# A change to a kernel

A Trainium2 kernel in raw Bass. Each change is traced through the code before it is run; then its result is given, and at the end why.

## The inputs

From the reference program:

~~~python
kernel_name = 'mk_adj_preln_d4_adj_512_a4b08d'
~~~

The reference program's inputs, by name, type and shape:

~~~text
x: float32 [2708, 512]
adj: float32 [2708, 2708]
L0_gnn_W: float32 [512, 512]
L0_gnn_a: float32 [1024, 1]
L0_gnn_wtrans: float32 [1024, 512]
L1_gnn_W: float32 [512, 512]
L1_gnn_a1: float32 [64, 8]
L1_gnn_a2: float32 [64, 8]
L1_gnn_a_ln: float32 [64]
L1_gnn_b_ln: float32 [64]
L2_gnn_W: float32 [512, 512]
L3_gnn_weight: float32 [512, 512]
L3_gnn_bias: float32 [512]
L3_gnn_node_w: float32 [512, 1]
L3_gnn_edge_w: float32 [512, 512]
~~~

## The kernel

This version passes the check below. Parts that the changes do not touch are left out, as marked.

~~~python
import math
from contextlib import ExitStack
import concourse.bass as bass
from concourse import mybir
F32 = mybir.dt.float32
F16 = mybir.dt.float16
BF16 = mybir.dt.bfloat16
F8 = mybir.dt.float8e5
U32 = mybir.dt.uint32
ALU = mybir.AluOpType
ACT = mybir.ActivationFunctionType
AXX = mybir.AxisListType.X
RMAX = bass.bass_isa.ReduceOp.max
RADD = bass.bass_isa.ReduceOp.add
P = 128
N = 2708
T = -(-N // P)
NP = T * P
LAST = N - (T - 1) * P
D = 512
KC = D // P
H = 8
DH = D // H
IB = T // 2
BW = 2 * P
BIG = 1e30
CLAMP = 1e28
WS = 64.0
# ... lines 29 to 35 left out
def ds(start, size):
    return bass.ds(start, size)
# ... lines 38 to 40 left out
class Kit:
    def __init__(self, nc, stack, prefix):
        self.nc, self.stack, self.prefix, self.semaphores = nc, stack, prefix, []
    def sb(self, name, shape, dt=F32, side=None):
        return self.stack.enter_context(self.nc.sbuf_tensor(f"{self.prefix}_{name}", [P] + list(shape), dt, side=side))
    def ps(self, name, shape, dt=F32):
        return self.stack.enter_context(self.nc.psum_tensor(f"{self.prefix}_{name}", [P] + list(shape), dt))
    def sems(self, names):
        made = [self.nc.alloc_semaphore(f"{self.prefix}_{n}") for n in names.split()]
        self.semaphores += made
        return made
# ... lines 52 to 54 left out
def flat(ap):
    return ap.rearrange("p o d -> p (o d)")
# ... lines 57 to 89 left out
    for first, stop in zip(cuts, cuts[1:]):
# ... lines 91 to 108 left out
        last = pe.matmul(out, a_lo[:, k, :], b_hi[:, k, columns], start=False, stop=(k == KC - 1), skip_group_check=True)
# ... lines 110 to 130 left out
    def scale(self, out, a, s1, op0=ALU.mult, s2=None, op1=ALU.bypass):
# ... lines 132 to 183 left out
    for n, (out, function, of, scale) in enumerate(questions):
        act.wait_ge(asked, n + 1)
        act.activation(out, of, function, scale=scale).then_inc(answered, 1)
def setup(nc, dram, keep):
    with ExitStack() as stack:
        kit = Kit(nc, stack, "setup")
        (loaded, made) = kit.sems("loaded made")
        with nc.Block() as block:
# ... lines 192 to 200 left out
            def _(pool):
                pool.memset(keep["ones16"][:], 1.0).then_inc(made, 1)
                pool.wait_ge(made, 2)
        kit.close()
def prep0(nc, dram, keep):
    with ExitStack() as stack:
        kit = Kit(nc, stack, "p0")
        x_all, h = kit.sb("x_all", [T, D]), kit.sb("h", [2, D])
        hT_hi, hT_lo = kit.sb("hT_hi", [2, KC, P], F16), kit.sb("hT_lo", [2, KC, P], F16)
        w = kit.sb("w", [2, KC, D])
        w_hi, w_lo = kit.sb("w_hi", [2, KC, D], F16), kit.sb("w_lo", [2, KC, D], F16)
        wa = kit.sb("wa", [KC, 2])
        wa_hi, wa_lo = kit.sb("wa_hi", [KC, 2], F16), kit.sb("wa_lo", [KC, 2], F16)
        wo = kit.sb("wo", [2, 2, D], F16)
        wd_hi, wd_lo = kit.sb("wd_hi", [KC, 2 * H], F16), kit.sb("wd_lo", [KC, 2 * H], F16)
        wt, avec = kit.sb("wt", [KC, D]), kit.sb("avec", [KC, 2])
        stats, mv = kit.sb("stats", [2, 6]), kit.sb("mv", [2, 2])
        std, rstd, nmr = kit.sb("std", [2]), kit.sb("rstd", [2]), kit.sb("nmr", [2])
        ugT = kit.sb("ugT", [P])
        tp = kit.ps("tp", [2, KC, P])
        main = kit.ps("main", [2, 2 * D])
# ... lines 222 to 227 stand in the diff
        x_in = kit.sems(" ".join(f"x_in{c}" for c in range(len(CHUNKS))))
        s = dict(zip("stats mv var std rstd nmr".split(),
                     kit.sems("stats mv var std rstd nmr")))
        w_in = kit.sems("w_in0 w_in1")
        (ext_made, top_made, shift_made, ug_link, v_in, voff_made) = kit.sems("ext_made top_made shift_made ug_link v_in voff_made")
        (w_hi_made, w_lo_made, wa_hi_made, wa_lo_made, gate, a_in, wa_made, wa_copied, h_ready, tp_ready, hi_ready, lo_done, prod_done, z_hi_done,
         z_lo_done, uv_done, uvt_ready, uvt_copied, rows_out, hsum_made, zero_made, hs_ready, hs_hi, hs_lo, cs_ready, cd_made) = kit.sems(
            "w_hi_made w_lo_made wa_hi_made wa_lo_made gate a_in wa_made wa_copied h_ready tp_ready hi_ready lo_done prod_done z_hi_done "
            "z_lo_done uv_done uvt_ready uvt_copied rows_out hsum_made zero_made hs_ready hs_hi hs_lo cs_ready cd_made")
        w1 = wt
        a12, a12s, prod = (w[:, i // 2, 2 * (i % 2):2 * (i % 2) + 2].rearrange("p k (h e) -> p (k h) e", e=DH) for i in range(3))
        wprod = [w[:, 1, n, :].rearrange("p (h e) -> p h e", e=DH) for n in range(2)]
        aln, bln = w[:, 1, 2, 0:DH], w[:, 1, 2, DH:2 * DH]
        wsum, wd = (w[:, 1, 3, n * P:n * P + KC * c].rearrange("p (k h) -> p k h", k=KC) for n, c in ((0, H), (1, 2 * H)))
        o_out = kit.sems("o_out0 o_out1")
        (w1_in, a12_in, ln_link, w1_hi_made, w1_lo_made, d_out) = kit.sems("w1_in a12_in ln_link w1_hi_made w1_lo_made d_out")
        x_t = tiles(dram["x0"])
        with nc.Block() as block:
            @block.sync
            def _(sp):
                for ring in (lo_done, prod_done, z_lo_done, uv_done, hsum_made):
                    sp.sem_inc(ring, 2)
# ... lines 250 to 261 left out
                sp.dma_start(aln, dram["aln"].broadcast_to([P, DH])).then_inc(a12_in, 16)
                sp.dma_start(bln, dram["bln"].broadcast_to([P, DH])).then_inc(a12_in, 16)
# ... lines 264 to 270 left out
                for i, part in enumerate((wd_hi, wd_lo)):
                    sp.dma_start(dram["w1s"][i].rearrange("p (k n) -> p k n", n=NX1)[:, :, D:NX1], part[:]).then_inc(d_out, 16)
# ... lines 273 to 279 left out
            def _(act):
                def normalise(t, b):
# ... lines 282 to 284 left out
                    act.activation(h[:, b, :], flat(x_all[:, ds(t, 1), :]), ACT.Relu,
                                   bias=nmr[:, b:b + 1], scale=rstd[:, b:b + 1]).then_inc(h_ready, 1)
                def high(t, b):
                    act.wait_ge(tp_ready, done(t))
                    act.wait_ge(prod_done, free(t))
# ... lines 290 to 296 stand in the diff
                def weights_1(k):
                    act.wait_ge(ln_link, CENTRED[k])
                    if k >= 2:
                        act.wait_ge(o_out[k % 2], 16 * (k // 2))
                    act.activation(wo[:, k % 2, 0], w1[:, k], ACT.Copy, scale=WS).then_inc(w1_hi_made, 1)
                act.sem_inc(tp_ready, 2)
# ... lines 303 to 306 left out
                act.activation(hT_hi[:, 0], tp[:, 1], ACT.Copy).then_inc(hs_hi, 1)
# ... lines 308 to 365 left out
            def _(dve):
                def rest(c):
                    dve.wait_ge(w_hi_made, c + 1)
                    dve.scalar_tensor_tensor(w_lo[:, c], w[:, c], WS, w_hi[:, c], ALU.mult, ALU.subtract).then_inc(w_lo_made, 1)
                def weights_a():
# ... lines 371 to 373 left out
                    dve.tensor_scalar(wa_hi[:], wa[:], WS, None, ALU.mult).then_inc(wa_hi_made, 1)
                    dve.wait_ge(wa_hi_made, 1)
                    dve.scalar_tensor_tensor(wa_lo[:], wa[:], WS, wa_hi[:], ALU.mult, ALU.subtract).then_inc(wa_lo_made, 1)
# ... lines 377 to 399 left out
                def rest_1(k):
# ... lines 401 to 403 left out
                    dve.scalar_tensor_tensor(wo[:, k % 2, 1], w1[:, k], WS, wo[:, k % 2, 0], ALU.mult, ALU.subtract).then_inc(w1_lo_made, 1)
                def dots_split():
                    then(dve.tensor_scalar(wd_hi[:], wd, WS, None, ALU.mult))
                    dve.scalar_tensor_tensor(wd_lo[:], wd, WS, wd_hi[:], ALU.mult, ALU.subtract).then_inc(w1_lo_made, 1)
                def several(*acts):
                    return lambda: [act() for act in acts]
                def split(t, b):
                    dve.wait_ge(hi_ready, t + 1)
                    dve.tensor_tensor(hT_lo[:, b], tp[:, b], hT_hi[:, b], ALU.subtract).then_inc(lo_done, 1)
                def dots(t, b):
                    dve.wait_ge(prod_done, done(t))
# ... lines 415 to 421 stand in the diff
                         (4, lambda t, b: shift(dve, t, b, mv, std, rstd, nmr, h_ready, s, gate)), (0, low),
                         before=[(-3, lambda: rest(0)), (-1, lambda: rest(1)), (-1, weights_a), (2, bias_products), (4, several(lambda: centre(0), lambda: centre(1))),
                                 (6, several(lambda: centre(2), lambda: centre(3))), (8, lambda: dot_columns(0)),
                                 (10, several(lambda: dot_columns(1), lambda: rest_1(0))), (12, several(lambda: dot_columns(2), lambda: rest_1(1))),
                                 (14, lambda: dot_columns(3)), (17, lambda: rest_1(2)), (18, several(lambda: rest_1(3), dots_split))] + [(t0 - 6, lambda c=c: here(c)) for c, (t0, n) in enumerate(CHUNKS)])
                dve.wait_ge(uv_done, done(T - 1))
                dve.wait_ge(voff_made, 1)
                dve.tensor_tensor(ext[:, 0], uv[:, 1], voff[:], ALU.add)
                dve.scalar_tensor_tensor(ext[:, 1], uv[:, 1], -1.0, voff[:], ALU.mult, ALU.add).then_inc(ext_made, 1)
                dve.wait_ge(ext_made, 1)
                dve.tensor_reduce(top[:], ext[:], AXX, ALU.max).then_inc(top_made, 1)
                dve.tensor_copy(ug[:, 0], uv[:, 0]).then_inc(ug_link, 1)
                dve.wait_ge(hs_hi, 1)
                dve.tensor_tensor(hT_lo[:, 0], tp[:, 1], hT_hi[:, 0], ALU.subtract).then_inc(hs_lo, 1)
                dve.wait_ge(shift_made, 1)
                dve.tensor_scalar(ext[:, 0], uv[:, 0], vshift[:, 0:1], None, ALU.add).then_inc(ug_link, 1)
                dve.tensor_scalar(ext[:, 1], uv[:, 0], vshift[:, 1:2], None, ALU.subtract).then_inc(ug_link, 1)
# ... lines 439 to 441 left out
                dve.scalar_tensor_tensor(ug[:, 1:3], uv[:, 0:1].broadcast_to([P, 2, T]), 0.2, ext[:], ALU.mult, ALU.subtract).then_inc(ug_link, 1)
# ... lines 443 to 445 left out
                dve.tensor_scalar(cd[:], main[:, 0, D:2 * D], 1.0 / (WS * N), None, ALU.mult).then_inc(cd_made, 1)
                dve.wait_ge(cd_made, 1)
                dve.scalar_tensor_tensor(cd[:], main[:, 0, 0:D], 1.0 / (WS * N), cd[:], ALU.mult, ALU.subtract).then_inc(cd_made, 1)
        kit.close()
def attention0(nc, dram, keep):
# ... lines 451 to 456 stand in the diff
        at8_pairs = keep["at16"][:].rearrange("p h t c -> p (h t c)")[:, 0:T * P].rearrange("p (h t c) -> p h t c", h=2, c=P)
        x_first = keep["x_first"]
        mv1, sd1 = kit.sb("mv1", [2, 8]), kit.sb("sd1", [3, 2])
        ug_row, one = kit.sb("ug_row", [2, 3, BW]), kit.sb("one", [1])
        u_row, g_row = ug_row[:, :, 0], ug_row[:, :, 1:3]
# ... lines 462 to 487 stand in the diff
            @block.sync
            def _(sp):
                def load_u(ib):
# ... lines 491 to 495 left out
                def load_mask(ib, half):
# ... lines 497 to 501 left out
                    else:
                        sp.dma_start(at32[:, 1, 0:HJ - 1], dram["adjT"][ib, :, HJ:T - 1, :]).then_inc(at_in[1], 16)
                        for r0 in COPIES:
                            sp.dma_start(at32[r0:r0 + LAST, 1, HJ - 1], dram["adjT"][ib, 0:LAST, T - 1, :]).then_inc(at_in[1], 16)
# ... lines 506 to 512 left out
                def store_x(ib):
                    sp.wait_ge(x_made, ib + 1)
# ... lines 515 to 517 left out
                sp.wait_ge(blank_made, 1)
                load_mask(0, 1)
                sp.wait_ge(v_made, 3)
                for r0 in COPIES[1:]:
# ... lines 522 to 528 stand in the diff
                        load_u(ib + 1)
                    load_x(max(ib - 1, 0)) if ib != 1 else None
                    if not more:
                        sp.dma_start(x_first.rearrange("p (q d) -> p q d", q=2), x_blocks("x1")[0]).then_inc(x1_in, 16)
# ... lines 533 to 535 left out
                    else:
                        store_mask(ib, 1)
                        sp.dma_start(keep["w1"][1], dram["w1s"][1]).then_inc(w1_in, 16)
                        for half in range(2):
                            sp.wait_ge(at8_out[half], 16 * IB)
# ... lines 541 to 545 left out
                        load_mask(ib + 1, 1)
                load_x(IB - 1)
                store_x(IB - 1)
            @block.gpsimd
# ... lines 550 to 558 stand in the diff
            @block.scalar
            def _(act):
                def relu(m):
                    ib, j = divmod(m, T)
                    if j == 0:
                        act.wait_ge(u_in[ib % 2], 16 * (ib // 2 + 1))
                    if m == T - 1:
                        act.wait_ge(v_packed, 96)
                    if m >= RR:
                        act.wait_ge(sc_made, m - RR + 1)
                    act.activation(r[:, m % RR, :], u_row[:, ib % 2, :], ACT.Relu, bias=keep["v08"][:, j:j + 1],
                                   scale=0.8).then_inc(r_made, 1)
                def exp(m):
# ... lines 572 to 575 left out
                    act.activation(e[:, m % RE, 0], sc[:, m % RS, 0], ACT.Exp, bias=keep["v02"][:, j:j + 1])
                    act.activation(e[:, m % RE, 1], sc[:, m % RS, 1], ACT.Exp, bias=negv[:, j:j + 1], scale=-1.0).then_inc(e_made, 1)
                def high(m):
                    act.wait_ge(pm_made, m + 1)
                    if m >= RP:
                        act.wait_ge(p_used, m - RP + 1)
                    act.activation(p_hi[:, m % RP], pm[:, m % RM], ACT.Copy).then_inc(hi_made, 1)
# ... lines 583 to 589 left out
                def convert_tile(m):
                    ib, j = divmod(m, T)
                    half, part = divmod(j, HJ)
                    if part == 0:
# ... lines 594 to 596 left out
                    if j < T - 1:
                        last = act.activation(at8[:, half, part], at32[:, half, part], ACT.Copy, saturate=False)
                    else:
                        act.wait_ge(blank_made, 1)
                        last = act.activation(at8[0:64, half, part], at32[0:64, half, part], ACT.Copy, scale=shrink[0:64, 0:1], saturate=False)
                    if part == HJ - 1:
                        last.then_inc(at8_ready[half], 1)
                def minus(ib, q):
                    n = 2 * ib + q
                    act.wait_ge(rden_made, ib + 1)
                    if ib > 0:
# ... lines 608 to 614 stand in the diff
                act.wait_ge(set_up, 1)
                act.activation(den[:, 0, 0:1], one[:], ACT.Exp)
                act.wait_ge(v_made, 3)
                for m in range(3):
                    relu(m)
                exp(0)
                for m in range(UNITS):
# ... lines 622 to 628 left out
                    if ib == IB - 1 and j == 9:
                        act.wait_ge(x1_link, 3)
                        act.activation(sd1[:, 0], sd1[:, 0], ACT.Sqrt).then_inc(x1_root, 1)
                    if ib == IB - 1 and j in (12, 13):
                        act.wait_ge(x1_link, 5)
                        q = j - 12
                        act.activation(x_first[:, q * D:(q + 1) * D], x_first[:, q * D:(q + 1) * D], ACT.Relu, bias=sd1[:, 2, q:q + 1],
# ... lines 636 to 645 stand in the diff
                def scores(m):
                    ib, j = divmod(m, T)
                    if j == 0:
                        dve.wait_ge(u_in[ib % 2], 16 * (ib // 2 + 1))
# ... lines 650 to 654 left out
                def mask(m):
                    ib, j = divmod(m, T)
                    half, part = divmod(j, HJ)
                    if part == 0:
# ... lines 659 to 663 left out
                    dve.scalar_tensor_tensor(pm[:, m % RM], e[:, m % RE], TOP,
                                             at32[:, half, part, :].unsqueeze(1).broadcast_to([P, 2, BW]), ALU.min, ALU.mult).then_inc(pm_made, 1)
                def low(m):
                    dve.wait_ge(hi_made, m + 1)
                    if m >= RP:
                        dve.wait_ge(p_used, m - RP + 1)
                    if m % T < T - 1:
                        dve.tensor_tensor(p_lo[:, m % RP], pm[:, m % RM], p_hi[:, m % RP], ALU.subtract).then_inc(lo_made, 1)
                    else:
                        low = p_hi[COPIES[2]:P, m % RP]
                        dve.tensor_tensor(low, pm[COPIES[2]:P, m % RM], low, ALU.subtract).then_inc(lo_made, 1)
# ... lines 675 to 683 stand in the diff
                                             sums, ALU.mult, ALU.add).then_inc(den_made, 1)
                    dve.wait_ge(den_made, ib + 1)
                    dve.reciprocal(den[:], den[:]).then_inc(rden_made, 1)
                def evacuate(ib, q):
                    n = 2 * ib + q
                    dve.wait_ge(rden_made, ib + 1)
                    dve.wait_ge(acc_made, n + 1)
# ... lines 691 to 699 stand in the diff
                    dve.wait_ge(iso_made, 2 * ib + 2)
                    dve.scalar_tensor_tensor(x[:], y[:], -1.0, x[:], ALU.max, ALU.add).then_inc(plus_made, 1)
                def finish(ib):
                    dve.wait_ge(plus_made, ib + 1)
                    dve.wait_ge(elu_made, ib + 1)
                    dve.scalar_tensor_tensor(x[:], o[:], 1.0, x[:], ALU.min, ALU.add).then_inc(x_made, 1)
# ... lines 706 to 725 left out
                dve.tensor_scalar(keep["v08"][:], uv[:, 1, :], 0.8, None, ALU.mult).then_inc(v_made, 1)
                dve.tensor_scalar(keep["v02"][:], uv[:, 1, :], 0.2, math.log(TOP), ALU.mult, ALU.add).then_inc(v_made, 1)
                dve.tensor_scalar(negv[:], uv[:, 1, :], -0.2, math.log(TOP), ALU.mult, ALU.add).then_inc(v_made, 1)
                scores(0)
                scores(1)
                for m in range(UNITS):
# ... lines 732 to 735 left out
                    if m > 0:
                        low(m - 1)
                    if ib > 0:
                        if j == DEN_AT:
# ... lines 740 to 745 stand in the diff
                            plus(ib - 1)
                        if j == FINISH_AT:
                            finish(ib - 1)
                    if ib + 1 == IB:
                        first_rows(j)
# ... lines 751 to 802 stand in the diff
                    order += [(ib, j, q) for j in range(2, T) for q in range(2)]
                for ib, j, q in order:
                    products(ib, j, q)
        kit.close()
def prep1(nc, dram, keep):
    with ExitStack() as stack:
        kit = Kit(nc, stack, "p1")
        x_all, h = kit.sb("x_all", [T, D]), kit.sb("h", [2, D])
        hT_hi, hT_lo = kit.sb("hT_hi", [2, KC, P], F16), kit.sb("hT_lo", [2, KC, P], F16)
        NX = D + 2 * H
        w_hi, w_lo = (part.rearrange("p (k n) -> p k n", n=NX) for part in keep["w1"])
# ... lines 814 to 818 left out
        w2, w2_hi, w2_lo = kit.sb("w2", [KC, D]), kit.sb("w2_hi", [KC, D], F16), kit.sb("w2_lo", [KC, D], F16)
# ... lines 820 to 828 left out
        main = kit.ps("main", [2, D])
        small = kit.ps("small", [2, 256])
        r, f2, d1, d2, nv = (keep[n] for n in ("r1", "f2", "d1", "d2", "nv"))
        x_in = kit.sems(" ".join(f"x_in{c}" for c in range(len(CH))))
        s = dict(zip("stats mv var std rstd nmr".split(), kit.sems("stats mv var std rstd nmr")))
        c_stored = kit.sems("c_stored0 c_stored1")
        (gate, ln_in, at_in, c_copied, v_in, link, h_ready, tp_ready, hi_ready, lo_done, prod_done, c_made, sq_made, ss_done,
         dots_done, sd_need, sd_made, g_made, g_all, e_need, e_made, up_ready, upt_made, upt_copied,
         rows_out, w2_in, w2_hi_made, w2_lo_made, w2_out, iso_turned, iso_copied, iso_out, iso_in) = kit.sems(
# ... lines 838 to 840 left out
        with nc.Block() as block:
            @block.sync
            def _(sp):
                for ring in (lo_done, prod_done, c_made, sq_made, ss_done, dots_done):
                    sp.sem_inc(ring, 2)
                for stored in c_stored:
                    sp.sem_inc(stored, 16)
                for ring in tuple(s.values()) + (h_ready,):
                    sp.sem_inc(ring, 2)
                for n_c, (t0, n) in enumerate(CH):
                    if t0 + n == T:
                        sp.wait_ge(x1_out, 16 * IB)
                    sp.dma_start(x_all[:, t0:t0 + n, :], x_t[:, t0:t0 + n, :]).then_inc(x_in[n_c], 16)
                sp.dma_start(valid[:], dram["valid"]).then_inc(v_in, 16)
                sp.dma_start(keep["aln"][:], dram["aln"].broadcast_to([P, DH])).then_inc(ln_in, 16)
                sp.dma_start(keep["bln"][:], dram["bln"].broadcast_to([P, DH])).then_inc(ln_in, 16)
                sp.dma_start(w2[:], dram["w2"].rearrange("(k p) n -> p k n", p=P)).then_inc(w2_in, 16)
                sp.wait_ge(iso_copied, 1)
                sp.dma_start(dram["isos"], isoT[0:T, :].bitcast(F16)).then_inc(iso_out, 16)
# ... lines 860 to 866 left out
                sp.wait_ge(at_in, 16 * IB)
# ... lines 868 to 879 left out
            def _(act):
                def normalise(t, b):
# ... lines 882 to 885 left out
                    act.activation(h[:, b, :], flat(x_all[:, ds(t, 1), :]), ACT.Relu,
                                   bias=nmr[:, b:b + 1], scale=rstd[:, b:b + 1]).then_inc(h_ready, 1)
# ... lines 888 to 1014 left out
LS = 2048.0
# ... lines 1016 to 1020 left out
def attention1(nc, dram, keep):
    with ExitStack() as stack:
        kit = Kit(nc, stack, "m1")
# ... lines 1024 to 1027 left out
        HT, WIDE = T // 2, T // 2 * P
# ... lines 1029 to 1049 left out
        nvs, vrow, minus, ones32 = kit.sb("nvs", [H, T]), kit.sb("vrow", [DH]), kit.sb("minus", [1]), kit.sb("ones32", [P])
        aln, bln, iso = keep["aln"], keep["bln"], keep["iso"]
        yo, den = kit.sb("yo", [2, HT, DH]), kit.sb("den", [HT])
        acc, column = kit.ps("acc", [2, 3, 512]), kit.ps("column", [2, 512])
# ... lines 1054 to 1067 left out
        def part(k, hf):
            return slice(hf * HT, (hf + 1) * HT) if k == 0 else slice(0, T)
# ... lines 1070 to 1081 left out
        with nc.Block() as block:
# ... lines 1083 to 1180 left out
            def _(dve):
# ... lines 1182 to 1204 left out
                def shrink(g):
# ... lines 1206 to 1415 left out
            def _(pe):
                def products(g, ch, n, ring):
# ... lines 1418 to 1420 left out
                    for t in range(HT):
                        to = acc[:, g % 2, t // 4, (t % 4) * P + n * DH:(t % 4) * P + (n + 1) * DH]
                        for j in range(nj):
                            mask = ring[:, q % RB, j, t * P:(t + 1) * P]
                            pe.matmul(to, mask, of[:, j0 + j, n, 0], start=(n == 0 and ch == 0 and j == 0 and t % 4 == 0), stop=False,
                                      skip_group_check=True)
                            last = pe.matmul(to, mask, of[:, j0 + j, n, 1], start=False, stop=(ch == NC - 1 and j == nj - 1),
                                             skip_group_check=True)
# ... lines 1429 to 1460 left out
def midpoint_factors(ch, sm, ss, v, factor):
    den, nn, rr, t1, t2, ln, ee, un, xn, th = (v[:, i, :] for i in range(10))
# ... lines 1463 to 1524 left out
def midpoint2(nc, dram, keep):
    with ExitStack() as stack:
        kit = Kit(nc, stack, "m2")
        HJ, EA = T // 2, 12
# ... lines 1529 to 1547 left out
        main = kit.ps("main", [2, D])
        small = kit.ps("small", [2, 512])
        hi, lo = tp[:].rearrange("p b k c -> p b (k c)"), main
# ... lines 1551 to 1567 left out
        both = lambda d: slice(2 * d, 2 * d + 2)
# ... lines 1569 to 1582 left out
        with nc.Block() as block:
# ... lines 1584 to 1610 left out
            def _(pe):
# ... lines 1612 to 1668 left out
                def first():
# ... lines 1670 to 1683 left out
            def _(act):
# ... lines 1685 to 1726 left out
                def first():
# ... lines 1728 to 1761 left out
            def _(dve):
# ... lines 1763 to 1829 left out
                def first():
# ... lines 1831 to 1880 left out
def prep3(nc, dram, keep):
    with ExitStack() as stack:
        kit = Kit(nc, stack, "p3")
# ... lines 1884 to 1894 left out
        main = kit.ps("main", [2, D])
# ... lines 1896 to 1904 left out
        with nc.Block() as block:
# ... lines 1906 to 1916 left out
            def _(act):
                def normalise(t, b):
                    act.wait_ge(s["nmr"], t + 1)
                    act.wait_ge(tp_ready, free(t))
                    act.activation(h[:, b, :], flat(x_all[:, ds(t, 1), :]), ACT.Relu,
                                   bias=nmr[:, b:b + 1], scale=rstd[:, b:b + 1]).then_inc(h_ready, 1)
# ... lines 1923 to 1965 left out
            def _(dve):
# ... lines 1967 to 1979 left out
                def low(t, b):
# ... lines 1981 to 1992 left out
def attention3(nc, dram, keep):
    with ExitStack() as stack:
        kit = Kit(nc, stack, "m3")
        CW, SB, RL, RX = 512, 3, 3, 3
        low = nc.dram_tensor("low3", (T, P, (T - 1) * P), F32).ap()
        rows = lambda t: LAST if t == T - 1 else P
        first = lambda t: t * P
# ... lines 2000 to 2011 left out
        x, bias = kit.sb("x", [RX, D]), kit.sb("bias", [D])
        valid, ne, one = kit.sb("valid", [T]), kit.sb("ne", [T]), kit.sb("one", [4, 1])
# ... lines 2014 to 2016 left out
        acc = kit.ps("acc", [2, D])
# ... lines 2018 to 2081 left out
        with nc.Block() as block:
# ... lines 2083 to 2147 left out
            def _(pe):
# ... lines 2149 to 2173 left out
                def sums(t):
                    pe.wait_ge(hil_made, t)
                    pe.wait_ge(lol_made, t)
                    r = rows(t)
                    for k in range(t):
                        pe.matmul(total[0:r], wT_hi[:, t % 2, k, 0:r], keep["ones16"][:, 0:1], start=(k == 0), stop=False,
                                  skip_group_check=True)
                        last = pe.matmul(total[0:r], wT_lo[:, t % 2, k, 0:r], keep["ones16"][:, 0:1], start=False, stop=(k == t - 1),
                                         skip_group_check=True)
                    last.then_inc(rsum_made, 1)
# ... lines 2184 to 2229 left out
            def _(dve):
# ... lines 2231 to 2303 left out
                def subtract(t):
# ... lines 2305 to 2338 left out
                    dve.tensor_scalar(valid[:], keep["iso"][:], -1.0, 1.0, ALU.mult, ALU.add).then_inc(v_link, 1)
# ... lines 2340 to 2379 left out
            def _(act):
# ... lines 2381 to 2392 left out
                def evacuate(t, c):
                    n0, n = EC[t][c]
                    q = BASE[t] + c
                    act.wait_ge(tt_made, q + 1)
                    last = None
                    if pieces(t, c):
                        lo, hi = beyond(t, c)
                        slot = SLOT[t, c]
                        before = writes(slot, earlier(t, c))
                        if before:
                            act.wait_ge(l_out[slot], before)
                        last = act.activation(lw[:, slot, 0:hi - lo], sc[:, q % SB, lo - n0:hi - n0], ACT.Copy)
                    if c == 0 and t + 1 < T:
                        r = rows(t + 1)
                        if t >= 1:
                            act.wait_ge(lou_made, t)
                            if t >= 2:
                                act.wait_ge(lol_made, t - 1)
                        last = act.activation(em[:, (t + 1) % 2, t, 0:r], sc[:, q % SB, P:P + r], ACT.Copy)
                    if last is not None:
                        last.then_inc(sc_used, 1)
                def exp_upper(t):
                    r, b, n0 = rows(t), t % 2, first(t)
                    act.wait_ge(nm_made, t + 1)
                    act.activation(emf[0:r, b, n0:N], emf[0:r, b, n0:N], ACT.Exp, bias=nm[0:r, b, :], accum_out=rs[0:r, b, :]).then_inc(expu_made, 1)
# ... lines 2418 to 2424 left out
                    act.activation(w_hi[0:r, n0:N], emf[0:r, b, n0:N], ACT.Copy).then_inc(hiu_made, 1)
                def exp_lower(t):
# ... lines 2427 to 2430 left out
                    if t >= 2:
                        act.wait_ge(acc_made, t - 1)
                    act.activation(wT_hi[:, b, 0:t, 0:r], lower(t), ACT.Copy).then_inc(hil_made, 1)
                def move(t, g):
# ... lines 2435 to 2437 left out
                    if g == 0 and t >= 2:
                        act.wait_ge(acc_made, t - 1)
                    act.activation(wT_hi[:, t % 2, j0:j0 + nj, 0:r], tw[:, 0, 0:nj, 0:r], ACT.Copy).then_inc(wt_hi, 1)
                act.sem_inc(am_made, 1)
# ... lines 2442 to 2462 left out
def build(nc, dram):
    dram = dram | {"w1s": nc.dram_tensor("w1s", (2, P, KC * (D + 2 * H)), F16).ap(),
                   "w2s": nc.dram_tensor("w2s", (2, P, KC, D), F16).ap(),
                   "at8": nc.dram_tensor("at8", (P, T, NP // 2), F16).ap(), "rows3": nc.dram_tensor("rows3", (3 * T, P), F32).ap(), "isos": nc.dram_tensor("isos", (T, P // 2), F16).ap()}
    with ExitStack() as stack:
        kit = Kit(nc, stack, "keep")
        keep = {"ident": kit.sb("ident", [P]), "ident16": kit.sb("ident16", [P], F16),
                "ones16": kit.sb("ones16", [P], F16), "iso": kit.sb("iso", [T]), "factor": kit.sb("factor", [T]),
                "ab": kit.sb("ab", [2 * H])}
        setup(nc, dram, keep)
        edge = ExitStack()
        kit_edge = Kit(nc, edge, "edge")
        keep["x_first"] = kit_edge.sb("x_first", [2 * D], side="right")[:]
# ... lines 2476 to 2482 stand in the diff
            keep["at16"] = kit_edge.sb("at16", [2, T // 2, BW], F16, side="right")
            keep["w1"] = [keep["at16"][:, half].rearrange("p t c -> p (t c)")[:, 0:KC * (D + 2 * H)] for half in range(2)]
            attention0(nc, dram, keep)
        with ExitStack() as layer:
            kit = Kit(nc, layer, "keep1")
            keep |= {n: kit.sb(n, [H, T]) for n in ("r1", "f2", "d1", "d2", "nv")}
            keep |= {"c": kit.sb("c", [3, T, DH]), "at8": kit.sb("at8", [T, NP // 2], F16),
                     "aln": kit.sb("aln", [DH]), "bln": kit.sb("bln", [DH])}
# ... lines 2491 to 2494 left out
            keep["x_all"] = kit_right.sb("x_all", [T, D], side="right")
            attention1(nc, dram, keep)
        with right:
            keep["rel"] = kit_right.sb("rel", [T, D], side="right")
            keep |= {"ss": kit_right.sb("ss", [2, T], side="right"), "sm": kit_right.sb("sm", [3, T], side="right")}
# ... lines 2500 to 2550 left out
~~~

## The check

Each version is built for the chip and then run in the instruction-level simulator with its race detector on. The run must end, and the outputs must be finite and agree with the reference within bounds. A version can fail by a data race, a semaphore race, a deadlock, NaN or inf, wrong values, a read of memory that it has not written, or a refusal by the build. The simulator fills memory that was never written with NaN and refuses most reads of bytes that still belong to an earlier tile. The race detector takes semaphore waits and drains, with what follows from them, as order. Queue order serves between TensorE's matmuls and transposes, except in the row-tile case below; on another engine it does not order a compute instruction's write after an earlier compute instruction's read, whatever the distance. It also counts as data races, when nothing orders them, two engines on one PSUM bank and 32-partition quadrant, reads included; two matmuls from different row tiles of one tiling mode into one bank and quadrant; and two Pool instructions in which different Q7 cores both read or both write the same 16 partitions, the cores being counted from each operand's start partition. A wait on an engine's compute instruction covers its earlier compute instructions. Most reads of SBUF or PSUM bytes last written under another tensor's name are refused, padding included.

## Change 1, to the kernel above

~~~diff
--- before.py
+++ after.py
@@ -222,6 +222,8 @@
         small = kit.ps("small", [2, 256])
         NX1, CENTRED = D + 2 * H, (5, 7, 9, 11)
         z_hi, z_lo, uv, cd = keep["z_hi"], keep["z_lo"], keep["uv"], keep["cd"]
+        of_tile = lambda z, t: z[:, ds(t, 1), :, 0:D].rearrange("p o s d -> p (o s) d")
+        signs = lambda b: main[:, b, :].rearrange("p (s d) -> p s d", s=2)
         hsum, ones32 = kit.sb("hsum", [D]), kit.sb("ones32", [P])
         ug, ext, top, vshift = kit.sb("ug", [3, T]), kit.sb("ext", [2, T]), kit.sb("top", [2]), kit.sb("vshift", [2])
         voff = kit.sb("voff", [T])
@@ -290,7 +292,7 @@
                     act.activation(hT_hi[:, b], tp[:, b], ACT.Copy).then_inc(hi_ready, 1)
                 def finish(t, b):
                     act.wait_ge(prod_done, done(t))
-                    act.activation(flat(z_hi[:, ds(t, 1), :]), main[:, b, :], ACT.Copy, scale=1 / WS).then_inc(z_hi_done, 1)
+                    act.activation(of_tile(z_hi, t), signs(b), ACT.Copy, scale=1 / WS).then_inc(z_hi_done, 1)
                 def weights(c):
                     act.wait_ge(w_in[c], 16)
                     act.activation(w_hi[:, c], w[:, c], ACT.Copy, scale=WS).then_inc(w_hi_made, 1)
@@ -415,7 +417,7 @@
                     dve.tensor_scalar(uv[:, :, ds(t, 1)], small[:, b, 0:2].unsqueeze(2), 1 / WS, None, ALU.mult).then_inc(uv_done, 1)
                 def low(t, b):
                     dve.wait_ge(z_hi_done, t + 1)
-                    dve.scalar_tensor_tensor(flat(z_lo[:, ds(t, 1), :]), main[:, b, :], 1 / WS, flat(z_hi[:, ds(t, 1), :]),
+                    dve.scalar_tensor_tensor(of_tile(z_lo, t), signs(b), 1 / WS, of_tile(z_hi, t),
                                              ALU.mult, ALU.subtract).then_inc(z_lo_done, 1)
                 here = lambda c: dve.wait_ge(x_in[c], 16)
                 pipeline(dve, (0, dots), (2, split), (5, lambda t, b: moments(dve, t, b, x_all, stats, mv, std, s, gate)),
@@ -451,6 +453,7 @@
     with ExitStack() as stack:
         kit = Kit(nc, stack, "m0")
         HJ, UNITS, TOP = T // 2, IB * T, 2.0 ** 15
+        CA = D - DH
         RR, RS, RE, RM, RP = 2, 3, 2, 3, 5
         at32 = kit.sb("at32", [2, HJ, BW])
         at8 = keep["at16"][:].rearrange("p h t c -> p (h t c)")[:, 0:T * P].bitcast(F8).rearrange("p (h t c) -> p h t c", h=2, c=BW)
@@ -462,26 +465,27 @@
         negv, cd = kit.sb("negv", [T]), keep["cd"]
         r, sc, e, pm = kit.sb("r", [RR, BW]), kit.sb("sc", [RS, 2, BW]), kit.sb("e", [RE, 2, BW]), kit.sb("pm", [RM, 2, BW])
         p_hi, p_lo = kit.sb("p_hi", [RP, 2, BW], F16), kit.sb("p_lo", [RP, 2, BW], F16)
-        ones_packed, shrink = kit.sb("ones_packed", [1], F16), kit.sb("shrink", [1])
+        shrink = kit.sb("shrink", [1])
         COPIES = (0, 32, 64)
         y, o, x = kit.sb("y", [2, D]), kit.sb("o", [2, D]), kit.sb("x", [2, D])
         den = kit.sb("den", [2, 2])
         acc = kit.ps("acc", [3, 2, D])
-        rowsum = kit.ps("rowsum", [2, 512])
+        side_bank = kit.ps("side", [2, 512])
+        side = side_bank[:, :, 0:4 * (DH + 2)].rearrange("p i (q s c) -> p i q s c", q=2, s=2)
         z_hi, z_lo = keep["z_hi"], keep["z_lo"]
-        ones, iso, uv = keep["ones16"], keep["iso"], keep["uv"]
+        iso, uv = keep["iso"], keep["uv"]
         u_in = kit.sems("u_in0 u_in1")
         at_in, at8_ready, at8_out = (kit.sems(f"{n}0 {n}1") for n in ("at_in", "at8_ready", "at8_out"))
         x_out = keep["x1_out"]
         (x1_in, x1_link, x1_root, x1_ready) = kit.sems("x1_in x1_link x1_root x1_ready")
         w1_in = keep["w1_in"]
         (x_in, set_up, v_made, r_made, sc_made, e_made, pm_made, hi_made, lo_made, p_used, acc_made,
-         den_made, rden_made, o_made, y_made, iso_made, iso_found, elu_made, plus_made, x_made, blank_made, v_packed, z_packed, ones_made) = kit.sems(
+         den_made, rden_made, o_made, y_made, iso_made, iso_found, elu_made, plus_made, x_made, blank_made, v_packed, z_packed, ones_made, os_made, ys_made) = kit.sems(
             "x_in set_up v_made r_made sc_made e_made pm_made hi_made lo_made p_used acc_made "
             "den_made rden_made o_made y_made iso_made iso_found elu_made plus_made x_made "
-            "blank_made v_packed z_packed ones_made")
+            "blank_made v_packed z_packed ones_made os_made ys_made")
         DEN_AT, EVACUATE_AT, ISO_AT, PLUS_AT, FINISH_AT = 1, (2, 4), (15, 16), 18, 20
-        O_AT, ELU_AT = (1, 3), 17
+        O_AT, ELU_AT, SIDE_O_AT, SIDE_AT = (1, 3), 17, 6, 8
         x_blocks = lambda name: dram[name].rearrange("(i q p) d -> i p q d", q=2, p=P)
         js = lambda half: slice(half * HJ, (half + 1) * HJ)
         with nc.Block() as block:
@@ -522,7 +526,7 @@
                     for of in (keep["v08"], keep["v02"], negv):
                         sp.dma_start(of[r0:r0 + LAST, T - 1:T], of[0:LAST, T - 1:T], allow_slow_non_contiguous=True).then_inc(v_packed, 16)
                 for r0, part in zip(COPIES[1:], (z_lo, z_hi)):
-                    sp.dma_start(z_hi[r0:r0 + LAST, T - 1, :], part[0:LAST, T - 1, :]).then_inc(z_packed, 16)
+                    sp.dma_start(z_hi[r0:r0 + LAST, T - 1, :, 0:D], part[0:LAST, T - 1, :, 0:D]).then_inc(z_packed, 16)
                 for ib in range(IB):
                     more = ib + 1 < IB
                     if more:
@@ -550,9 +554,9 @@
             def _(pool):
                 pool.memset(one[:], 1.0).then_inc(set_up, 1)
                 pool.wait_ge(set_up, 1)
-                for n, (to, r0, r1, value) in enumerate(((ones_packed, 0, 32, 1.0), (ones_packed, 32, 64, 0.0), (ones_packed, 64, P, 1.0),
-                                                         (shrink, 0, 32, 1.0), (shrink, 32, 64, 1 / LS))):
-                    pool.memset(to[r0:r1, :], value).then_inc(ones_made, 1)
+                ones = z_hi[:].rearrange("p t s d -> p (t s) d")[:, :, D:D + 1]
+                for n, (to, value) in enumerate(((ones, 1.0), (ones[32:64, 2 * T - 2:2 * T], 0.0), (shrink[0:32, :], 1.0), (shrink[32:64, :], 1 / LS))):
+                    pool.memset(to, value).then_inc(ones_made, 1)
                     pool.wait_ge(ones_made, n + 1)
                 pool.memset(at8[:, 1, HJ - 1], 0.0)
                 pool.memset(at32[:, 1, HJ - 1], 0.0).then_inc(blank_made, 1)
@@ -608,7 +612,10 @@
                         act.wait_ge(x_made, ib)
                     if q == 1:
                         act.wait_ge(acc_made, n + 1)
-                    act.activation(o[:, q], acc[:, n % 3, 1], ACT.Identity, scale=den[:, q, 1:2], bias=one[:, 0:1]).then_inc(o_made, 1)
+                    act.activation(o[:, q, 0:CA], acc[:, n % 3, 1, 0:CA], ACT.Identity, scale=den[:, q, 1:2], bias=one[:, 0:1]).then_inc(o_made, 1)
+                def minus_side(ib):
+                    for q in range(2):
+                        act.activation(o[:, q, CA:D], side[:, ib % 2, q, 1, 0:DH], ACT.Identity, scale=den[:, q, 1:2], bias=one[:, 0:1]).then_inc(os_made, 1)
                 def elu(ib):
                     act.wait_ge(iso_made, 2 * ib + 2)
                     act.activation(o[:], y[:], ACT.Exp, bias=one[:, 0:1]).then_inc(elu_made, 1)
@@ -636,10 +643,13 @@
                                        scale=sd1[:, 1, q:q + 1]).then_inc(x1_ready, 1)
                     if ib > 0 and j in O_AT:
                         minus(ib - 1, O_AT.index(j))
+                    if ib > 0 and j == SIDE_O_AT:
+                        minus_side(ib - 1)
                     if ib > 0 and j == ELU_AT:
                         elu(ib - 1)
-                for q in range(2):
-                    minus(IB - 1, q)
+                minus(IB - 1, 0)
+                minus_side(IB - 1)
+                minus(IB - 1, 1)
                 elu(IB - 1)
             @block.vector
             def _(dve):
@@ -675,9 +685,11 @@
                 def denominator(ib):
                     dve.wait_ge(acc_made, 2 * ib + 1)
                     if ib > 0:
+                        dve.wait_ge(os_made, 2 * ib)
                         dve.wait_ge(o_made, 2 * ib)
+                        dve.wait_ge(ys_made, 2 * ib)
                         dve.wait_ge(y_made, 2 * ib)
-                    sums = rowsum[:, ib % 2, 0:4].rearrange("p (q s) -> p q s", s=2)
+                    sums = side[:, ib % 2, :, :, DH]
                     dve.tensor_scalar(iso[:, 2 * ib:2 * ib + 2], sums[:, :, 0], 0.0, None, ALU.is_equal).then_inc(iso_found, 1)
                     dve.wait_ge(iso_found, ib + 1)
                     dve.scalar_tensor_tensor(den[:], iso[:, 2 * ib:2 * ib + 2].unsqueeze(2).broadcast_to([P, 2, 2]), float(N),
@@ -691,9 +703,14 @@
                     dve.wait_ge(o_made, n + 1)
                     if ib > 0:
                         dve.wait_ge(x_made, ib)
-                    dve.scalar_tensor_tensor(y[:, q], acc[:, n % 3, 0], den[:, q, 0:1], o[:, q], ALU.mult, ALU.subtract).then_inc(y_made, 1)
+                    dve.scalar_tensor_tensor(y[:, q, 0:CA], acc[:, n % 3, 0, 0:CA], den[:, q, 0:1], o[:, q, 0:CA], ALU.mult, ALU.subtract).then_inc(y_made, 1)
+                def evacuate_side(ib):
+                    for q in range(2):
+                        dve.wait_ge(os_made, 2 * ib + 2)
+                        dve.scalar_tensor_tensor(y[:, q, CA:D], side[:, ib % 2, q, 0, 0:DH], den[:, q, 0:1], o[:, q, CA:D], ALU.mult, ALU.subtract).then_inc(ys_made, 1)
                 def isolated(ib, q):
                     dve.wait_ge(y_made, 2 * ib + q + 1)
+                    dve.wait_ge(ys_made, 2 * ib + q + 1)
                     dve.scalar_tensor_tensor(y[:, q], cd[:], iso[:, 2 * ib + q:2 * ib + q + 1], y[:, q], ALU.mult, ALU.add).then_inc(iso_made, 1)
                 def plus(ib):
                     dve.wait_ge(x_in, 16 * (ib + 1))
@@ -740,6 +757,8 @@
                             denominator(ib - 1)
                         if j in EVACUATE_AT:
                             evacuate(ib - 1, EVACUATE_AT.index(j))
+                        if j == SIDE_AT:
+                            evacuate_side(ib - 1)
                         if j in ISO_AT:
                             isolated(ib - 1, ISO_AT.index(j))
                         if j == PLUS_AT:
@@ -751,52 +770,54 @@
                 low(UNITS - 1)
                 dve.wait_ge(x1_ready, 2)
                 denominator(IB - 1)
-                for q in range(2):
-                    evacuate(IB - 1, q)
+                evacuate(IB - 1, 0)
+                evacuate_side(IB - 1)
+                evacuate(IB - 1, 1)
                 for q in range(2):
                     isolated(IB - 1, q)
                 plus(IB - 1)
                 finish(IB - 1)
             @block.tensor
             def _(pe):
-                def sums(ib, j, q, s, lo):
-                    part = (p_hi, p_lo)[lo][:, (ib * T + j) % RP, s, q * P:(q + 1) * P]
-                    return pe.matmul(rowsum[:, ib % 2, 2 * q + s:2 * q + s + 1], part, (ones if j < T - 1 else ones_packed)[:, 0:1],
-                                     start=(j == 0 and q == 0 and s == 0 and lo == 0), stop=(j == T - 1), skip_group_check=True)
+                def part(m, q, s, low):
+                    return (p_hi, p_lo)[low][:, m % RP, s, q * P:(q + 1) * P]
+                def wide(m, n, q, s, low, z, first, last):
+                    of = slice(0, CA)
+                    return pe.matmul(acc[:, n % 3, s, of], part(m, q, s, low), z[:, m % T, s, of], start=first, stop=last, skip_group_check=True)
+                def narrow(m, q, s, low, z, first, last):
+                    columns = DH + (z is z_hi)
+                    return pe.matmul(side[:, m // T % 2, q, s, 0:columns], part(m, q, s, low), z[:, m % T, s, CA:CA + columns],
+                                     start=first, stop=last, skip_group_check=True)
                 def products(ib, j, q):
                     m, n = ib * T + j, 2 * ib + q
                     if j == 0:
                         if n >= 3:
                             pe.wait_ge(y_made, n - 2)
                         if ib >= 2 and q == 0:
-                            pe.wait_ge(rden_made, ib - 1)
+                            pe.wait_ge(ys_made, 2 * ib - 2)
+                    if m == 0:
+                        pe.wait_ge(ones_made, 2)
                     if m == T - 1:
                         pe.wait_ge(z_packed, 32)
-                        pe.wait_ge(ones_made, 3)
                     pe.wait_ge(lo_made, m + 1)
-                    for s in range(2):
-                        to = acc[:, n % 3, s]
-                        hi, lo = (part[:, m % RP, s, q * P:(q + 1) * P] for part in (p_hi, p_lo))
-                        of = slice(s * D, (s + 1) * D)
-                        last = pe.matmul(to, hi, z_hi[:, j, of], start=(j == 0), stop=(j == T - 1), skip_group_check=True)
-                        if j == T - 1:
-                            continue
-                        pe.matmul(to, hi, z_lo[:, j, of], start=False, stop=False, skip_group_check=True)
-                        pe.matmul(to, lo, z_hi[:, j, of], start=False, stop=False, skip_group_check=True)
                     if j < T - 1:
                         for s in range(2):
-                            for low_part in range(2):
-                                last = sums(ib, j, q, s, low_part)
-                    if j == T - 1 and q == 0:
-                        for qs in range(4):
-                            last = sums(ib, j, qs // 2, qs % 2, 0)
-                    if j == T - 1:
-                        last.then_inc(acc_made, 1)
+                            for low, z in ((0, z_hi), (0, z_lo), (1, z_hi)):
+                                begin = j == 0 and not low and z is z_hi
+                                wide(m, n, q, s, low, z, begin, False)
+                                last = narrow(m, q, s, low, z, begin and q == 0 and s == 0, False)
                         if q == 1:
-                            pe.wait_ge(acc_made, n + 1)
-                            pe.sem_inc(p_used, 1)
-                    elif q == 1:
-                        last.then_inc(p_used, 1)
+                            last.then_inc(p_used, 1)
+                        return
+                    for s in range(2):
+                        last = wide(m, n, q, s, 0, z_hi, False, True)
+                        if q == 0:
+                            for of in range(2):
+                                last = narrow(m, of, s, 0, z_hi, False, True)
+                    last.then_inc(acc_made, 1)
+                    if q == 1:
+                        pe.wait_ge(acc_made, n + 1)
+                        pe.sem_inc(p_used, 1)
                 order = []
                 for ib in range(IB):
                     order += [(ib, j, 0) for j in range(2)] + [(ib, j, 1) for j in range(2)]
@@ -2476,7 +2497,7 @@
         keep["w1_in"], keep["x1_out"] = (nc.alloc_semaphore(n) for n in ("w1_in", "x1_out"))
         with ExitStack() as layer:
             kit = Kit(nc, layer, "keep0")
-            keep |= {"z_hi": kit.sb("z_hi", [T, 2 * D], F16), "z_lo": kit.sb("z_lo", [T, 2 * D], F16),
+            keep |= {"z_hi": kit.sb("z_hi", [T, 2, D + 2], F16), "z_lo": kit.sb("z_lo", [T, 2, D], F16),
                      "uv": kit.sb("uv", [2, T]), "cd": kit.sb("cd", [D]),
                      "v08": kit.sb("v08", [T]), "v02": kit.sb("v02", [T])}
             prep0(nc, dram, keep)
~~~

### Trace

1. Hunks in order.
- prep0: views `of_tile`, `signs`; `finish` and `low` write `z_hi`/`z_lo` columns 0:D per sign from `main[:, b]`.
- attention0: `CA = 448`; `ones_packed` goes; PSUM `rowsum` becomes `side_bank` [2, 512], viewed as `side` [i, q, s, 66]; semaphores `os_made`, `ys_made`; `SIDE_O_AT = 6`, `SIDE_AT = 8`.
- SP: the packing DMA copies `z_hi[.., T-1, :, 0:D]`.
- Pool: memsets of column D of `z_hi` and of `shrink`; `ones_made` ends at 4.
- ACT: `minus` narrowed to 0:CA; `minus_side` added in loop and tail.
- DVE: `denominator` gains two waits and reads `side[..., DH]`; `evacuate` narrowed; `evacuate_side` added; `isolated` waits on `ys_made`.
- PE: `wide` into `acc`, `narrow` into `side`; `rden_made` wait replaced by `ys_made`; `ones_made` wait moved to m == 0.
- build: `z_hi` [T, 2, 514], `z_lo` [T, 2, 512].

2. Shapes and space. T = 22, LAST = 20, IB = 11, DH = 64. `side` uses 4 × 66 = 264 fp32 columns of a 512-column bank. PSUM holds `acc` 6 banks plus `side_bank` 2, as before. `z_hi` grows by 22 × 2 × 2 × 2 = 176 bytes a partition. `of_tile` groups o (size 1) with s, giving [P, 2, 512], matching `signs`. The `narrow` moving operand is columns 448:513 of `z_hi` or 448:512 of `z_lo`, both in range.

3. Who writes column 512 of `z_hi`? The Pool memset `ones`, on all 128 partitions and 44 (t, s) rows, under the name `z_hi`. The second memset zeroes partitions 32:64 of rows 42:44, after `pool.wait_ge(ones_made, 1)`. PE waits `ones_made >= 2` at m == 0, before the first `narrow`. Column 513 is never written, and no printed access reaches it: the DMA stops at D, `narrow` at 513. The DMA bytes (0:D) and the memset bytes (column D) are disjoint.

4. `shrink`. Its memsets raise `ones_made` to 3 and 4, each waited on by Pool before `blank_made` fires. The printed reader, `convert_tile`, waits `blank_made >= 1`, which closes it. A wait on `ones_made >= 5` elsewhere would hang; the printed hunks carry none.

5. Written-bits in `side`. The Trainium skill, PSUM — Partial Sum Buffer, states that a start clears the bits of the whole bank on the quadrants written, and later matmuls overwrite where the bit is clear. The only start is `begin and q == 0 and s == 0`, at j = 0, the first product in `order` for each ib. For (q0, s1), (q1, s0), (q1, s1) the first `narrow` uses `z_hi`, 65 columns, and overwrites; the `z_lo` one adds on 64; `lo × z_hi` adds on 65. Column 64 thus gathers hi·1 + lo·1, the old row sum. At j = 21, q = 0, four `narrow` calls cover both q and both s, with ones of 1/0/1 on the packed partitions, as `ones_packed` had. `wide` starts each `acc[n % 3, s]` bank at j = 0. The arithmetic is unchanged.

6. PE reuse of `side[ib % 2]`. ib = 2 waits `ys_made >= 2`, both `evacuate_side(0)` instructions; ib = 10 waits 18, `evacuate_side(8)`. That DVE instruction follows `denominator` on DVE and itself waited `os_made >= 2ib + 2`, so ACT's reads are covered too. `evacuate_side(0)` runs at DVE ib = 1, j = 8, well before PE needs it. The same wait also covers the dropped `rden_made` one.

7. ACT against DVE on the `side` bank. `minus_side(ib-1)` has no wait of its own, but `minus(ib-1, 0)` earlier on ACT waited `rden_made >= ib`, which follows the `denominator` reads of `side`, which waited `acc_made >= 2ib - 1`, raised by the last `narrow`. It also waited `x_made`, freeing `o`. `evacuate_side` waits for both ACT reads by `os_made`. `denominator(ib)` waits `os_made >= 2ib` and `ys_made >= 2ib` before rewriting `den`. No two engines share the bank unordered.

8. `acc` reuse. PE waits `y_made >= n - 2`; `evacuate(n-3)` waited `o_made`, so ACT's read is covered. For the ACT/DVE pair on `acc[n % 3]`, s = 1 and s = 0 lie in different banks.

9. Write of `y[:, q, CA:D]` and `o[:, q, CA:D]` after the previous block's readers. `evacuate_side(ib)` follows `evacuate(ib, 0)`, which waited `x_made >= ib`; `finish` waited `plus_made` and `elu_made`, so `plus` and `elu` reads of `y` are done. `isolated(ib, q)` waits `y_made` and `ys_made` at 2ib + q + 1 for both column ranges. `elu` writes all of `o` after `iso_made >= 2ib + 2`, and `isolated(ib, 1)` waited `ys_made >= 2ib + 2` and `y_made >= 2ib + 2`, so every read of `o` is finished.

10. Semaphore values. `os_made` and `ys_made` each have one incrementing engine, two per ib, ending at 22. Waits: `os_made` at 2ib, 2ib + 2; `ys_made` at 2ib, 2ib - 2, 2ib + q + 1. All are reachable and come from a single in-order producer. `p_used` rises once per m, as before.

11. Could the loop stall? DVE at (ib, j = 8) blocks until ACT reaches (ib, j = 6). In ACT iteration m the printed prologue (`relu` 0..2, `exp(0)`) suggests `relu(m+3)`, `exp(m+1)`, `high(m)`; the loop lines 622 to 628 and 732 to 735 are left out. `relu(m+3)` needs `sc_made >= m + 2`, `high(m)` needs `pm_made >= m + 1`, which DVE, with `scores` two ahead, supplies by iteration m. DVE has completed iteration j = 7 and part of 8 when it blocks, two beyond what ACT at j = 6 needs. `p_used >= m - 4` needs PE at j = 1, q = 1, which waits `y_made >= n - 2`, from `evacuate(ib-1, 0)` at j = 2, already passed. In the other direction `denominator(ib-1)` at j = 1 needs the side work of ib - 2, a whole block earlier. No cycle forms.

12. Tail, ib = 10. ACT: `minus(10, 0)` after `rden_made >= 11`, `minus_side(10)` to `os_made = 22`, `minus(10, 1)` after `acc_made >= 22`. DVE: `denominator(10)` needs `os_made`, `ys_made` at 20, made at ib = 10, j = 6 and 8; `evacuate(10, 0)` needs `o_made >= 21`; `evacuate_side` needs 22; `evacuate(10, 1)` needs `o_made >= 22`. PE's last product (10, 21, 1) writes only `acc`. Each wait is met in order.

13. Operands. The Pool memsets target SBUF with start partitions 0 and 32, fp16 at even byte offsets (row pitch 1028 bytes). Each matmul output is fp32 within one bank, at most 448 columns. `evacuate_side` takes one PSUM tensor input, with `den` as pointer scalar. The DMA's last dimension is a contiguous 1 KiB run. On a 65-column fp16 moving operand the Trainium skill does not say more than the 512 limit, which it meets.

14. Weighing. No fault was found on the printed lines. The riskiest new access is `minus_side` reading `side` and `den` with no wait of its own; `act.wait_ge(rden_made, ib + 1)` in the preceding `minus` closes it. Residual risks are the 176 added bytes of SBUF, a builder objection to the odd-width matmul, and the unseen loop lines. The forecast is a pass.

Verdict before the run: it passes the check (chance of passing: 77 in 100).

### Result

The version passed the check. It also gave the right result on a Trainium2 chip.

## Why change 1 passed

A near version failed with a data race:

~~~text
PsumBankConflict: PSUM bank conflict (core 0): DVE READ(m0_side) and the earlier Activation READ(m0_side) both use PSUM bank 6, partitions 0-31, and nothing orders them: the earlier instruction is Activation instruction #1362 and engine DVE is only synchronized with Activation instructions through #1361.
Prior Instruction I-4238 : ACT Activation out=[dt.float32@m0_o_set+960:[[1024, 128], [1, 64]]] in=[dt.float32@m0_side_set+198:[[1024, 128], [1, 64]], dt.float32@m0_one_set:[[1, 128], [1, 1]], dt.float32@m0_den_set+3:[[4, 128], [1, 1]], 0] func=ActivationFunctionType.Identity  update:S[m0_os_made]++1
[cut]
~~~

From that version to this one:

~~~diff
--- before.py
+++ after.py
@@ -707,5 +707,5 @@
                 def evacuate_side(ib):
                     for q in range(2):
-                        dve.wait_ge(os_made, 2 * ib + q + 1)
+                        dve.wait_ge(os_made, 2 * ib + 2)
                         dve.scalar_tensor_tensor(y[:, q, CA:D], side[:, ib % 2, q, 0, 0:DH], den[:, q, 0:1], o[:, q, CA:D], ALU.mult, ALU.subtract).then_inc(ys_made, 1)
                 def isolated(ib, q):
~~~

The change is most fragile at the `side` bank, which two engines now read: `minus_side` on ScalarE takes `side[:, ib % 2, q, 1, 0:DH]` and `evacuate_side` on VectorE takes `side[:, ib % 2, q, 0, 0:DH]`. All four (q, s) slices fill 4 × 66 = 264 columns of one 512-column bank. The Trainium skill, PSUM — Partial Sum Buffer, states that two engines on one bank and quadrant collide, reads against reads and disjoint columns included.

The line that keeps it right is `dve.wait_ge(os_made, 2 * ib + 2)`, which holds both VectorE reads until both ScalarE reads are complete. The near version waited `2 * ib + q + 1`: enough for the data in `o[:, q, CA:D]`, but for q = 0 it covers only the first activation. The message agrees. I-4238 reads `m0_side_set+198`, which is 132 + 66, so q = 1, s = 1, and writes `m0_o_set+960`, which is 512 + 448. DVE was ordered only through #1361, one short of #1362; its read is the q = 0 one, since for q = 1 both versions wait for the same count. The passing version was right on a chip; no chip run of the near version is shown.

The trace in hindsight. The forecast was right. Step 7 decided it: it set the two engines against the `side` bank and closed the pair with "`evacuate_side` waits for both ACT reads by `os_made`". Step 14 ranked `minus_side` as riskiest, while the near version broke at the `os_made` wait in `evacuate_side`. Step 11 rested on left-out loop lines and a guessed order of `relu`, `exp` and `high`; step 4 could not see other `ones_made` waits. The result settles the 176 added bytes of SBUF, the 65-column matmul, and the absence of a stall.

To carry over. When a change packs several results into one PSUM bank and ScalarE and VectorE both read it, check that the second engine's wait count covers all of the first engine's reads of that bank, not just the one that produced its own input.
